# A change to a kernel

A Trainium2 kernel in raw Bass. Each change is traced through the code before it is run; then its result is given, and at the end why.

## The inputs

From the reference program:

~~~python
kernel_name = 'mk_adj_ffn_d2_adj_r2_a02c66'
~~~

The reference program's inputs, by name, type and shape:

~~~text
x: float32 [128, 64, 128]
adj: float32 [128, 64, 64]
L0_gnn_W: float32 [128, 128]
L0_gnn_a: float32 [256, 1]
L0_ffn_Wr: float32 [128, 8]
L0_ffn_W1s: float32 [128, 512]
L0_ffn_b1s: float32 [512]
L0_ffn_W2s: float32 [512, 128]
L0_ffn_b2s: float32 [128]
L0_ffn_W1p: float32 [8, 128, 512]
L0_ffn_b1p: float32 [8, 512]
L0_ffn_W2p: float32 [8, 512, 128]
L0_ffn_b2p: float32 [8, 128]
L1_gnn_W_t: float32 [128, 128]
L1_gnn_b_t: float32 [128]
L1_gnn_W_h: float32 [128, 128]
L1_gnn_theta: float32 [128, 128]
L1_ffn_Wg: float32 [128, 8]
L1_ffn_bg: float32 [8]
L1_ffn_W1: float32 [8, 128, 256]
L1_ffn_b1: float32 [8, 256]
L1_ffn_W2: float32 [8, 256, 128]
L1_ffn_b2: float32 [8, 128]
~~~

## The kernel

This version passes the check below. Parts that the changes do not touch are left out, as marked.

~~~python
from contextlib import ExitStack
import concourse.bass as bass
from concourse import mybir
F32 = mybir.dt.float32
F16 = mybir.dt.float16
ALU = mybir.AluOpType
ACT = mybir.ActivationFunctionType
AX_X = mybir.AxisListType.X
P = 128
D = 128
C = 4
BLK = C * P
E = 8
TOPS = 2
WSCALE = 256.0
ALPHA = 0.2
# ... lines 17 to 22 stand in the diff
):
    graphs, nodes, _ = x.shape
    gpt = P // nodes
    NB = graphs * nodes // BLK
    SH = W1s.shape[1] // P
    K0 = W1p.shape[2] // P
    K1 = W1.shape[2] // P
    A_SLOTS = SH + E * K0
    SLOTS = A_SLOTS + E * K1
    UNIT_LEN = [SH] + [K0] * E + [K1] * E
    UNITS = len(UNIT_LEN)
    A_UNITS = 1 + E
    UNIT_OF = [u for u, k in enumerate(UNIT_LEN) for _ in range(k)]
    FIRST = [sum(UNIT_LEN[:u]) for u in range(UNITS)]
    LAST = [sum(UNIT_LEN[:u + 1]) - 1 for u in range(UNITS)]
# ... lines 38 to 62 stand in the diff
    def in_blocks(eng, body):
        body(-1)
        body(0)
        body(1)
        with eng.Fori(2, NB - 1) as i:
            body(i)
        body(NB - 1)
# ... lines 70 to 77 stand in the diff
    def block_of(view, b):
        return view[b] if isinstance(b, int) else view[bass.ds(b, 1)].rearrange("b p c d -> (b p) c d")
    with ExitStack() as ctx:
        def sb(name, shape, dt=F32):
            return ctx.enter_context(nc.sbuf_tensor(name, shape, dt))
        def sem(name):
            return ctx.enter_context(nc.semaphore(name))
        ps_h = [ctx.enter_context(nc.psum_tensor(f"ps_h{k}", [P, BLK], F32)) for k in range(2)]
        ps_y = [ctx.enter_context(nc.psum_tensor(f"ps_y{k}", [P, BLK], F32)) for k in range(2)]
        s0, s1, s2, s3 = (ctx.enter_context(nc.psum_tensor(f"ps_s{k}", [P, BLK], F32)) for k in range(4))
        w1h = sb("w1h", [P, SLOTS, P], F16)
# ... lines 89 to 94 stand in the diff
        gat_w = sb("gat_w", [P, D])
        theta_w = sb("theta_w", [P, D])
        wh_w = sb("wh_w", [P, D])
        wt_w = sb("wt_w", [P, D])
# ... lines 99 to 101 left out
        ROWS = SLOTS + UNITS + 3
        A_ROW = SLOTS + UNITS
        rows = sb("rows", [ROWS, P])
        cols = sb("cols", [P, ROWS])
        b2x = sb("b2x", [P, UNITS])
        bt_half = sb("bt_half", [P, 1])
        gat_wT = sb("gat_wT", [P, D])
# ... lines 109 to 117 left out
        x_in = sb("x_in", [P, C, D])
# ... lines 119 to 122 left out
        xn_a = sb("xn_a", [P, C, D])
# ... lines 124 to 131 left out
        x1n = sb("x1n", [P, C, D])
        x1 = sb("x1", [P, C, D])
        adj_b = sb("adj_b", [P, C, nodes])
        st_b = sb("st_b", [P, C, 6])
        mv_b = sb("mv_b", [P, C, 2])
        rs_b = sb("rs_b", [P, 2, C])
        dg_b = sb("dg_b", [P, 3, C])
        an_b = sb("an_b", [P, C, P])
        at_b = sb("at_b", [P, BLK])
        xn_b = sb("xn_b", [P, C, D])
        xt_b = sb("xt_b", [P, BLK])
        f_b = sb("f_b", [P, C, D])
        tg_b = sb("tg_b", [P, BLK])
        het_b = sb("het_b", [P, BLK])
        d_b = sb("d_b", [P, BLK])
        o_b = sb("o_b", [P, BLK])
        x2 = sb("x2", [P, C, D])
        x3 = sb("x3", [P, C, D])
        x4 = sb("x4", [P, C, D])
# ... lines 151 to 171 left out
                    sem(f"{s}{n}") for s in ("stats", "rstd", "xn", "tr", "hi", "lo", "logits"))
# ... lines 173 to 176 left out
        gates = [Gate(0), Gate(1)]
        scaled = sb("scaled", [P, BLK])
        h32 = [sb(f"h32_{k}", [P, BLK]) for k in range(H_SLOTS)]
        hhi = [sb(f"hhi_{k}", [P, BLK], F16) for k in range(H_SLOTS)]
        hlo = [sb(f"hlo_{k}", [P, BLK], F16) for k in range(H_SLOTS)]
# ... lines 182 to 190 left out
        x_landed, adja_landed, adjb_landed, stored = sem("x_landed"), sem("adja_landed"), sem("adjb_landed"), sem("stored")
# ... lines 192 to 194 left out
        b_stats, b_rstd, b_xn, b_tr, b_xt, b_deg, b_norm, b_adjn = (sem(n) for n in (
            "b_stats", "b_rstd", "b_xn", "b_tr", "b_xt", "b_deg", "b_norm", "b_adjn"))
        b_f, b_fn, b_atr, b_at, b_gate, b_tanh, b_het, b_hets, b_hom, b_mix, b_exp, b_elu, b_otr, x3_made = (
            sem(n) for n in ("b_f", "b_fn", "b_atr", "b_at", "b_gate", "b_tanh", "b_het", "b_hets", "b_hom",
                             "b_mix", "b_exp", "b_elu", "b_otr", "x3_made"))
        x2_made, x4_made = sem("x2_made"), sem("x4_made")
        up = sem("up")
        gelu = sem("gelu")
        low = sem("low")
        down = sem("down")
        evac = sem("evac")
        summed = sem("summed")
        SMALL = 15
        CONSTS = 7 + E
        STATS, SOFT, TOP, X1N, MIX = 2 * C, 8, 13, C + 1, 4
# ... lines 210 to 213 left out
        def _(sp):
            for dst, src in (
                (gat_w[:], gat_W), (theta_w[:], theta), (wh_w[:], W_h), (wt_w[:], W_t),
                (gate_f[:, 0], Wr), (gate_f[:, 1], Wg),
                (rows[0:SH], b1s.rearrange("(k p) -> k p", p=P)),
                (rows[SH:A_SLOTS], b1p.rearrange("e (k p) -> (e k) p", p=P)),
                (rows[A_SLOTS:SLOTS], b1.rearrange("e (k p) -> (e k) p", p=P)),
                (rows[SLOTS:SLOTS + 1], b2s.rearrange("(k p) -> k p", p=P)),
                (rows[SLOTS + 1:SLOTS + 1 + E], b2p), (rows[SLOTS + 1 + E:SLOTS + UNITS], b2),
# ... lines 223 to 225 left out
            ):
                sp.dma_start(dst, src).then_inc(small_in, 16)
            def weight_pieces():
                for n in range(2 * PIECES):
                    p, second = n // 2, n % 2
                    if n >= STAGES:
                        sp.wait_ge(w_lo, n - STAGES + 1)
                    if p == 0:
                        src = W2s.rearrange("(k p) d -> p k d", p=P) if second else W1s.rearrange("d (k p) -> d k p", p=P)
                        sp.dma_start(stage[n % STAGES][:], src).then_inc(stage_in[n % STAGES], 16)
                    elif p <= E:
                        src = (W2p[p - 1].rearrange("(k p) d -> p k d", p=P) if second
                               else W1p[p - 1].rearrange("d (k p) -> d k p", p=P))
                        sp.dma_start(stage[n % STAGES][:], src).then_inc(stage_in[n % STAGES], 16)
                    else:
                        e = (p - 1 - E) * (C // K1)
                        for j in range(C // K1):
                            src = (W2[e + j].rearrange("(k p) d -> p k d", p=P) if second
                                   else W1[e + j].rearrange("d (k p) -> d k p", p=P))
                            sp.dma_start(stage[n % STAGES][:, j * K1:(j + 1) * K1], src)\
                              .then_inc(stage_in[n % STAGES], 16)
            def masks_out(i, db, g):
                sp.wait_ge(g.mask_row, count(i, 1, db, 1))
                sp.dma_start(g.dram, g.mt[:]).then_inc(g.row_out, 16)
                sp.wait_ge(g.row_out, count(i, 16, db, 16))
                for k in range(E // 2):
                    src = g.dram[2 * k * C:2 * (k + 1) * C].rearrange("(u r) p -> u (r p)", u=1)
# ... lines 253 to 279 stand in the diff
            pool.memset(ident[:], 0.0).then_inc(consts, 1)
            pool.memset(ones[:], 1.0).then_inc(consts, 1)
            pool.memset(neg_half[:], -0.5).then_inc(consts, 1)
# ... lines 283 to 291 left out
            def rstd(i, db, mv, rs, stats, done):
                pool.wait_ge(stats, count(i, STATS, db, STATS))
                pool.tensor_tensor(rs[:, 0, :], mv[:, :, 1], eps[:, 0, :], ALU.add).then_inc(done, 1)
                pool.wait_ge(done, count(i, 2, db, 1))
                pool.tensor_tensor(rs[:, 1, :], rs[:, 0, :], neg_half[:], ALU.pow).then_inc(done, 1)
            def adj_norm(i, db):
                pool.wait_ge(b_deg, count(i, 1, db, 1))
                pool.tensor_tensor(dg_b[:, 1, :], dg_b[:, 0, :], eps[:, 1, :], ALU.add).then_inc(b_norm, 1)
                pool.wait_ge(b_norm, count(i, 2, db, 1))
                pool.tensor_tensor(dg_b[:, 2, :], dg_b[:, 1, :], neg_half[:], ALU.pow).then_inc(b_norm, 1)
                pool.wait_ge(b_norm, count(i, 2, db, 2))
                need(pool, b_at, count(i, 1, db, 0))
                for h in range(gpt):
                    ps = slice(h * nodes, (h + 1) * nodes)
                    pool.tensor_tensor(an_b[ps, :, ps], adj_b[ps, :, :], bcast(dg_b[ps, 2, :], nodes),
# ... lines 307 to 322 stand in the diff
            def weight_piece(n):
                p = n // 2
                hi = (w2h if n % 2 else w1h)[:, C * p:C * p + C, :]
                halves = 1 if p <= E else C // K1
                before = sum(16 * (1 if m // 2 <= E else C // K1) for m in range(n % STAGES, n, STAGES))
                act.wait_ge(stage_in[n % STAGES], before + 16 * halves)
                act.activation(hi, stage[n % STAGES][:], ACT.Copy, scale=WSCALE).then_inc(w_hi, 1)
            def setup():
                act.wait_ge(small_in, 16 * SMALL)
                act.activation(gate_h[:], gate_f[:], ACT.Copy, scale=WSCALE).then_inc(gate_hi, 1)
            def copy_out(i, db, dst, src, ready, done, free=None):
                act.wait_ge(ready, count(i, 1, db, 1))
                if free is not None:
                    need(act, *free)
                act.activation(dst, src, ACT.Copy).then_inc(done, 1)
            def gate_tanh(i, db, g):
                act.wait_ge(g.top, count(i, TOP, db, TOP))
                act.activation(g.th[:], g.m[:, 4, :], ACT.Tanh, scale=0.5).then_inc(g.tanh, 1)
            def mask_rows(i, db, g, units_before):
                need(act, evac, units_before)
                act.wait_ge(g.mask_tr, count(i, 1, db, 1))
                need(act, g.row_out, count(i, 16, db, 0))
# ... lines 345 to 396 stand in the diff
                        weight_piece(s)
            in_blocks(act, iteration)
        @block.vector
        def _(dve):
            def weight_piece(n):
# ... lines 402 to 407 stand in the diff
                dve.memset(pr_a[:], 0.0).then_inc(zeroed, 1)
                dve.wait_ge(zeroed, 1)
                dve.wait_ge(gate_hi, 1)
                dve.scalar_tensor_tensor(gate_l[:], gate_f[:], WSCALE, gate_h[:], ALU.mult,
                                         ALU.subtract).then_inc(setup_dve, 1)
                dve.wait_ge(setup_pe, 1)
                dve.tensor_copy(cols[:], s3[:, 0:ROWS]).then_inc(setup_dve, 1)
                dve.tensor_copy(gat_wT[:], s2[:, 0:D]).then_inc(setup_dve, 1)
                dve.wait_ge(setup_dve, 3)
                dve.tensor_scalar(b2x[:], cols[:, SLOTS:SLOTS + UNITS], WSCALE, None, ALU.mult).then_inc(setup_dve, 1)
                dve.tensor_scalar(bt_half[:], cols[:, A_ROW + 2:A_ROW + 3], 0.5, None, ALU.mult).then_inc(setup_dve, 1)
                dve.wait_ge(setup_pe, 2)
                dve.tensor_copy(wa[:], s2[:, 0:2]).then_inc(setup_dve, 1)
                dve.wait_ge(setup_dve, 6)
                dve.tensor_copy(wa2_rep[:], wa[:, 1:2].to_broadcast([P, P])).then_inc(setup_dve, 1)
            def stats(i, db, src, st, mv, done):
                for c in range(C):
                    dve.bn_stats(st[:, c, :], src[:, c, :]).then_inc(done, 1)
                for c in range(C):
                    if c == 0:
                        dve.wait_ge(done, count(i, STATS, db, C))
                        dve.memset(carrier[:], 0.0)
                    dve.bn_aggr(mv[:, c, :], st[:, c, :]).then_inc(done, 1)
            def normed(i, db, dst, src, mv, rs, rstd, done):
                dve.wait_ge(rstd, count(i, 2, db, 2))
                for c in range(C):
                    ins = dve.tensor_scalar(dst[:, c, :], src[:, c, :], mv[:, c, 0:1], rs[:, 1, c:c + 1],
                                            ALU.subtract, ALU.mult)
                ins.then_inc(done, 1)
            def softmax_logits(i, db):
# ... lines 438 to 442 left out
                for h in range(gpt):
                    ps = slice(h * nodes, (h + 1) * nodes)
                    dve.tensor_reduce(s1c[ps, 1, :], s2j[ps, :, h, :], AX_X, ALU.max).then_inc(a_soft, 1)
                dve.wait_ge(a_soft, at(3))
                for h in range(gpt):
                    ps = slice(h * nodes, (h + 1) * nodes)
                    ins = dve.tensor_tensor(u_a[ps], s2j[ps, :, h, :], bcast(s1c[ps, 0, :], nodes), ALU.add)
                ins.then_inc(a_soft, 1)
                dve.tensor_tensor(s1c[:, 2, :], s1c[:, 0, :], s1c[:, 1, :], ALU.add).then_inc(a_soft, 1)
                dve.wait_ge(a_soft, at(5))
                dve.scalar_tensor_tensor(s1c[:, 3, :], s1c[:, 2, :], ALPHA, s1c[:, 2, :], ALU.mult, ALU.max)\
                   .then_inc(a_soft, 1)
                dve.scalar_tensor_tensor(u_a[:], u_a[:], ALPHA, u_a[:], ALU.mult, ALU.max).then_inc(a_soft, 1)
                dve.wait_ge(a_soft, at(7))
                dve.tensor_tensor(u_a[:], u_a[:], bcast(s1c[:, 3, :], nodes), ALU.subtract).then_inc(a_soft, 1)
            def softmax_numerators(i, db):
                dve.wait_ge(a_exp, count(i, 1, db, 1))
                dve.wait_ge(adja_landed, count(i, 16, db, 16))
                for h in range(gpt):
                    ps = slice(h * nodes, (h + 1) * nodes)
                    ins = dve.scalar_tensor_tensor(pr_a[ps, :, ps], adj_a[ps], 1.0e-6, e_a[ps], ALU.add, ALU.mult)
                ins.then_inc(a_prob, 1)
            def add_attention(i, db):
# ... lines 466 to 468 left out
                for c in range(C):
                    dve.scalar_tensor_tensor(x1n[:, c, :], s1[:, c * D:(c + 1) * D], rr_a[:, c:c + 1], x_in[:, c, :],
                                             ALU.mult, ALU.add).then_inc(a_x1n, 1)
            def low_parts(i, db, g, bank):
                dve.wait_ge(g.hi_s, count(i, 1, db, 1))
                dve.tensor_tensor(g.lo[:], bank[:], g.hi[:], ALU.subtract).then_inc(g.lo_s, 1)
            def top_two(i, db, g, bank):
# ... lines 476 to 480 left out
                if g is gates[0]:
                    dve.tensor_scalar(g.lg[:], logits, 1.0 / WSCALE, None, ALU.mult).then_inc(g.top, 1)
                else:
                    dve.scalar_tensor_tensor(g.lg[:], logits, 1.0 / WSCALE,
                                             bg_b[:].unsqueeze(1).to_broadcast([P, C, E]), ALU.mult,
                                             ALU.add).then_inc(g.top, 1)
                n = 1
                for k, src in enumerate((g.lg, g.lg2)):
                    dve.wait_ge(g.top, at(n))
                    dve.tensor_reduce(g.m[:, 2 * k, :], src[:], AX_X, ALU.max).then_inc(g.top, 1)
# ... lines 491 to 493 left out
                    dve.tensor_tensor(g.q[:, 2 * k + 1], g.q[:, 2 * k], ramp_b, ALU.mult).then_inc(g.top, 1)
                    dve.wait_ge(g.top, at(n + 3))
                    dve.tensor_reduce(g.m[:, 2 * k + 1, :], g.q[:, 2 * k + 1], AX_X, ALU.max).then_inc(g.top, 1)
# ... lines 497 to 500 left out
                    if k == 0:
                        dve.wait_ge(g.top, at(n))
                        dve.scalar_tensor_tensor(g.lg2[:], g.one[:, 0], NOT_AGAIN, g.lg[:], ALU.mult, ALU.add)\
# ... lines 504 to 506 left out
                dve.tensor_tensor(g.m[:, 4, :], g.m[:, 2, :], g.m[:, 0, :], ALU.subtract).then_inc(g.top, 1)
            def masks(i, db, g):
                if g is gates[0]:
                    dve.wait_ge(g.tanh, count(i, 1, db, 1))
                    dve.tensor_scalar(g.w[:, 0, :], g.th[:], -0.5, 0.5, ALU.mult, ALU.add).then_inc(g.mask_d, 1)
                    dve.tensor_scalar(g.w[:, 1, :], g.th[:], 0.5, 0.5, ALU.mult, ALU.add).then_inc(g.mask_d, 1)
                    dve.wait_ge(g.mask_d, count(i, 5, db, 2))
                    for k in range(TOPS):
                        dve.tensor_tensor(g.q[:, k], g.one[:, k], bcast(g.w[:, k, :], E), ALU.mult)\
                           .then_inc(g.mask_d, 1)
                    dve.wait_ge(g.mask_d, count(i, 5, db, 4))
                    a, b = g.q[:, 0], g.q[:, 1]
                else:
# ... lines 520 to 640 stand in the diff
            def transposes(bank, src):
                for c in range(C):
                    ins = pe.transpose(bank[:, c * P:(c + 1) * P], src[:, c * P:(c + 1) * P], ident[:])
                return ins
            def flat(t):
                return t[:].rearrange("p c d -> p (c d)")
            def setup():
                pe.wait_ge(consts, CONSTS)
                pe.wait_ge(small_in, 16 * SMALL)
                pe.transpose(s3[:, 0:ROWS], rows[:], ident[0:ROWS, 0:ROWS])
                pe.transpose(s2[:, 0:D], gat_w[:], ident[:]).then_inc(setup_pe, 1)
                pe.wait_ge(setup_dve, 3)
                pe.matmul(s2[:, 0:2], gat_wT[:], cols[:, A_ROW:A_ROW + 2], start=True, stop=True).then_inc(setup_pe, 1)
            def up_product(i, s):
                g = gates[0] if s < A_SLOTS else gates[1]
                if s == 0 or s == A_SLOTS:
# ... lines 657 to 677 stand in the diff
                    o = bank[:, c * E:(c + 1) * E]
                    t = slice(c * P, (c + 1) * P)
                    pe.matmul(o, g.hi[:, t], gate_h[:, n, :], start=True, stop=False)
                    pe.matmul(o, g.hi[:, t], gate_l[:, n, :], start=False, stop=False)
                    ins = pe.matmul(o, g.lo[:, t], gate_h[:, n, :], start=False, stop=True)
                ins.then_inc(g.logits, 1)
            def mask_transpose(i, db, g, bank):
# ... lines 685 to 751 stand in the diff
                                t = slice(c * P, (c + 1) * P)
                                pe.matmul(s0[:, c:c + 1], pt_a[:, t], ones[:, 0:1], start=True, stop=True)
                            for c in range(C):
# ... lines 755 to 780 stand in the diff
          "L1_gnn_theta", "L1_ffn_Wg", "L1_ffn_bg", "L1_ffn_W1", "L1_ffn_b1", "L1_ffn_W2", "L1_ffn_b2"]
def kernel(**inputs):
# ... lines 783 to 795 left out
~~~

## The check

Each version is built for the chip and then run in the instruction-level simulator with its race detector on. The run must end, and the outputs must be finite and agree with the reference within bounds. A version can fail by a data race, a semaphore race, a deadlock, NaN or inf, wrong values, a read of memory that it has not written, or a refusal by the build. The simulator fills memory that was never written with NaN and refuses most reads of bytes that still belong to an earlier tile.

## Change 1, to the kernel above

~~~diff
--- before.py
+++ after.py
@@ -17,6 +17,7 @@
 NOT_AGAIN = -1.0e30
 H_SLOTS = 4
 LAG = 3
+WHOLE = (5, 15, 25, 33, 43)
 def mk_adj_ffn_kernel(
     nc, x, adj, gat_W, gat_a, Wr, W1s, b1s, W2s, b2s, W1p, b1p, W2p, b2p,
     W_t, b_t, W_h, theta, Wg, bg, W1, b1, W2, b2, out,
@@ -38,25 +39,24 @@
     assert gpt == 2 and A_SLOTS % H_SLOTS == 0 and SLOTS % H_SLOTS == 0 and SH == K0
     def count(i, per_block, db, n):
         return per_block * i + (per_block * db + n)
-    def chunks(i, s):
-        if isinstance(i, int) and i == 0:
-            return s
-        if isinstance(i, int) and i == NB:
-            return A_SLOTS + SLOTS * (NB - 1) + s - A_SLOTS
-        return SLOTS * i + (A_SLOTS - SLOTS + s)
-    def units(i, u):
-        if isinstance(i, int) and i == 0:
-            return u
-        if isinstance(i, int) and i == NB:
-            return A_UNITS + UNITS * (NB - 1) + u - A_UNITS
-        return UNITS * i + (A_UNITS - UNITS + u)
-    def sums(i, u):
-        n = max(u - 1, 0) - (1 if u > A_UNITS else 0)
-        if isinstance(i, int) and i == 0:
-            return n
-        if isinstance(i, int) and i == NB:
-            return E + (2 * E - 1) * (NB - 1) + n - E
-        return (2 * E - 1) * i + (E - (2 * E - 1) + n)
+    def before(i, n, in_layer0, in_all, back=0):
+        if isinstance(i, int):
+            i, back = i - back, 0
+            if i == 0:
+                return n
+            if i == NB:
+                n -= in_layer0
+        return in_all * i + (in_layer0 - in_all + n - in_all * back)
+    def chunks(i, s, back=0):
+        return before(i, s, A_SLOTS, SLOTS, back)
+    def lows(i, s, back=0):
+        def split(n):
+            return n - sum(w < n for w in WHOLE)
+        return before(i, split(s), split(A_SLOTS), split(SLOTS), back)
+    def units(i, u, back=0):
+        return before(i, u, A_UNITS, UNITS, back)
+    def sums(i, u, back=0):
+        return before(i, max(u - 1, 0) - (1 if u > A_UNITS else 0), E, 2 * E - 1, back)
     def need(eng, sem, value):
         if not isinstance(value, int) or value > 0:
             eng.wait_ge(sem, value)
@@ -70,8 +70,8 @@
         body(NB)
     def has(i):
         if not isinstance(i, int):
-            return True, True, True
-        return 0 <= i < NB, 1 <= i <= NB, i + 1 < NB
+            return True, True, True, True
+        return 0 <= i < NB, 1 <= i <= NB, i + 1 < NB, 2 <= i <= NB
     x_v = x.rearrange("(b c g) n d -> b (g n) c d", c=C, g=gpt)
     out_v = out.rearrange("(b c g) n d -> b (g n) c d", c=C, g=gpt)
     adj_v = adj.rearrange("(b c g) n m -> b (g n) c m", c=C, g=gpt)
@@ -89,6 +89,7 @@
         w1l = sb("w1l", [P, SLOTS, P], F16)
         w2h = sb("w2h", [P, SLOTS, P], F16)
         w2l = sb("w2l", [P, SLOTS, P], F16)
+        w2f = sb("w2f", [P, len(WHOLE), P])
         PIECES = SLOTS // C
         STAGES = 8
         stage = [sb(f"stage{k}", [P, C, P]) for k in range(STAGES)]
@@ -253,27 +254,30 @@
                     sp.dma_start(g.mb[:, 2 * k:2 * k + 2, :].rearrange("p e t -> p (e t)"),
                                  src.to_broadcast([P, 2 * BLK])).then_inc(g.mb_in[k], 16)
             def iteration(i):
-                experts0, layer1, next0 = has(i)
+                experts0, layer1, next0, last1 = has(i)
                 if next0:
                     src_x, src_a = block_of(x_v, i + 1), block_of(adj_v, i + 1)
                     need(sp, a_x1n, count(i, X1N, 1, 0))
                     sp.dma_start(x_in[:], src_x).then_inc(x_landed, 16)
                     sp.dma_start(adj_a[:], src_a).then_inc(adja_landed, 16)
-                if layer1:
-                    src_b = block_of(adj_v, i - 1)
-                    need(sp, b_adjn, count(i, 2, -1, 0))
+                if experts0:
+                    src_b = block_of(adj_v, i)
+                    need(sp, b_adjn, count(i, 2, 0, 0))
                     sp.dma_start(adj_b[:], src_b).then_inc(adjb_landed, 16)
+                if last1:
+                    store(i, -2)
                 if isinstance(i, int) and i == -1:
                     weight_pieces()
                 if layer1:
                     masks_out(i, -1, gates[1])
                 if next0:
                     masks_out(i, 1, gates[0])
-                if layer1:
-                    dst = block_of(out_v, i - 1)
-                    sp.wait_ge(x4_made, count(i, 1, -1, 1))
-                    sp.dma_start(dst, x4[:]).then_inc(stored, 16)
+            def store(i, db):
+                dst = block_of(out_v, i + db)
+                sp.wait_ge(x4_made, count(i, 1, db, 1))
+                sp.dma_start(dst, x4[:]).then_inc(stored, 16)
             in_blocks(sp, iteration)
+            store(NB, -1)
             sp.wait_ge(stored, 16 * NB)
         @block.gpsimd
         def _(pool):
@@ -307,16 +311,16 @@
                                        ALU.mult).then_inc(b_adjn, 1)
                     pool.wait_ge(b_adjn, count(i, 2, db, h + 1))
             def iteration(i):
-                experts0, layer1, next0 = has(i)
-                if layer1:
-                    rstd(i, -1, mv_b, rs_b, b_stats, b_rstd)
-                    adj_norm(i, -1)
+                experts0, layer1, next0, last1 = has(i)
                 if next0:
                     rstd(i, 1, mv_a, rs_a, a_stats, a_rstd)
                 if layer1:
                     rstd(i, -1, gates[1].mv, gates[1].rs, gates[1].stats, gates[1].rstd)
                 if next0:
                     rstd(i, 1, gates[0].mv, gates[0].rs, gates[0].stats, gates[0].rstd)
+                if experts0:
+                    rstd(i, 0, mv_b, rs_b, b_stats, b_rstd)
+                    adj_norm(i, 0)
             in_blocks(pool, iteration)
         @block.scalar
         def _(act):
@@ -345,52 +349,54 @@
                 act.activation(g.mt[:], (s1 if g is gates[0] else s3)[0:E * C, 0:P], ACT.Copy,
                                scale=1.0 / WSCALE).then_inc(g.mask_row, 1)
             def iteration(i):
-                experts0, layer1, next0 = has(i)
+                experts0, layer1, next0, last1 = has(i)
                 for s in range(SLOTS):
+                    if layer1:
+                        if s == 2:
+                            copy_out(i, -1, at_b[:], s2[:], b_atr, b_at)
+                        if s == 3:
+                            act.wait_ge(b_gate, count(i, 1, -1, 1))
+                            act.activation(tg_b[:], s3[:], ACT.Tanh, bias=bt_half[:, 0:1], scale=0.5)\
+                               .then_inc(b_tanh, 1)
+                        if s == 7:
+                            copy_out(i, -1, het_b[:], s2[:], b_het, b_hets)
+                        if s == 12:
+                            act.wait_ge(b_mix, count(i, MIX, -1, MIX))
+                            act.activation(d_b[:], d_b[:], ACT.Exp).then_inc(b_exp, 1)
+                        if s == 23:
+                            copy_out(i, -1, gates[1].hi[:], s2[:], gates[1].tr, gates[1].hi_s)
+                        if s == 30:
+                            mask_rows(i, -1, gates[1], units(i, 0) if experts0 else units(i, A_UNITS))
                     if next0:
-                        if s == 8:
+                        if s == 5:
                             copy_out(i, 1, xt_a[:], s0[:], a_tr, a_xt)
-                        if s == 14:
+                        if s == 10:
                             copy_out(i, 1, wh_a[:], s1[:], a_wh, a_whs)
-                        if s == 15:
+                        if s == 12:
                             act.wait_ge(a_soft, count(i, SOFT, 1, SOFT))
                             act.activation(e_a[:], u_a[:], ACT.Exp).then_inc(a_exp, 1)
-                        if s == 20:
+                        if s == 16:
                             copy_out(i, 1, pt_a[:], s0[:], a_ptr, a_pt)
-                        if s == 37:
+                        if s == 38:
                             if experts0:
                                 act.wait_ge(up, chunks(i, A_SLOTS))
                             copy_out(i, 1, gates[0].hi[:], s0[:], gates[0].tr, gates[0].hi_s)
-                        if s == 42:
+                        if s == 43:
                             gate_tanh(i, 1, gates[0])
-                        if s == 46:
+                        if s == 47:
                             mask_rows(i, 1, gates[0], units(i, A_UNITS) if experts0 else 0)
-                    if layer1:
-                        if s == 5:
-                            copy_out(i, -1, xt_b[:], s2[:], b_tr, b_xt)
-                        if s == 9:
-                            copy_out(i, -1, at_b[:], s2[:], b_atr, b_at)
-                        if s == 10:
-                            act.wait_ge(b_gate, count(i, 1, -1, 1))
-                            act.activation(tg_b[:], s3[:], ACT.Tanh, bias=bt_half[:, 0:1], scale=0.5)\
-                               .then_inc(b_tanh, 1)
-                        if s == 12:
-                            copy_out(i, -1, het_b[:], s2[:], b_het, b_hets)
-                        if s == 15:
-                            act.wait_ge(b_mix, count(i, MIX, -1, MIX))
-                            act.activation(d_b[:], d_b[:], ACT.Exp).then_inc(b_exp, 1)
-                        if s == 24:
-                            copy_out(i, -1, gates[1].hi[:], s2[:], gates[1].tr, gates[1].hi_s)
-                        if s == 31:
-                            mask_rows(i, -1, gates[1], units(i, 0) if experts0 else units(i, A_UNITS))
+                    if experts0 and s == 49:
+                        copy_out(i, 0, xt_b[:], s2[:], b_tr, b_xt)
                     if (experts0 and s < A_SLOTS) or (layer1 and s >= A_SLOTS):
                         k = s % H_SLOTS
                         act.wait_ge(up, chunks(i, s + 1))
                         need(act, down, chunks(i, s + 1) - H_SLOTS)
-                        act.activation(h32[k][:], ps_h[s % 2][:], ACT.Gelu, bias=cols[:, s:s + 1],
-                                       scale=1.0 / WSCALE).then_inc(gelu, 1)
-                        act.activation(hhi[k][:], ps_h[s % 2][:], ACT.Gelu, bias=cols[:, s:s + 1],
-                                       scale=1.0 / WSCALE).then_inc(gelu, 1)
+                        ins = act.activation(h32[k][:], ps_h[s % 2][:], ACT.Gelu, bias=cols[:, s:s + 1],
+                                             scale=1.0 / WSCALE)
+                        if s not in WHOLE:
+                            ins = act.activation(hhi[k][:], ps_h[s % 2][:], ACT.Gelu, bias=cols[:, s:s + 1],
+                                                 scale=1.0 / WSCALE)
+                        ins.then_inc(gelu, 1)
                     if isinstance(i, int) and i == -1 and s < 2 * PIECES:
                         if s == 0:
                             setup()
@@ -402,6 +408,9 @@
                 p = n // 2
                 hi, lo = ((w2h, w2l) if n % 2 else (w1h, w1l))
                 dve.wait_ge(w_hi, n + 1)
+                for j, w in enumerate(WHOLE):
+                    if n % 2 and w // C == p:
+                        dve.tensor_scalar(w2f[:, j, :], stage[n % STAGES][:, w % C, :], WSCALE, None, ALU.mult)
                 dve.scalar_tensor_tensor(lo[:, C * p:C * p + C, :], stage[n % STAGES][:], WSCALE,
                                          hi[:, C * p:C * p + C, :], ALU.mult, ALU.subtract).then_inc(w_lo, 1)
             def setup():
@@ -520,121 +529,127 @@
                     a, b = g.one[:, 0], g.one[:, 1]
                     dve.wait_ge(g.top, count(i, TOP, db, TOP))
                 dve.tensor_tensor(g.mask[:].rearrange("p e c -> p c e"), a, b, ALU.add).then_inc(g.mask_d, 1)
-            def unit_out(i, u):
+            def unit_out(i, u, back=0):
                 g = gates[0] if u < A_UNITS else gates[1]
-                dve.wait_ge(down, chunks(i, LAST[u] + 1))
+                dve.wait_ge(down, chunks(i, LAST[u] + 1, back))
                 y = ps_y[u % 2]
                 if u == 0:
                     dve.tensor_scalar(g.acc[:], y[:], b2x[:, 0:1], 1.0 / WSCALE, ALU.add, ALU.mult).then_inc(evac, 1)
                     return
                 e = (u - 1) % E
                 if e % 2 == 0:
-                    dve.wait_ge(g.mb_in[e // 2], count(i, 16, 0 if u < A_UNITS else -1, 16))
+                    dve.wait_ge(g.mb_in[e // 2], count(i, 16, 0 if u < A_UNITS else -1 - back, 16))
                 dst = g.acc if u == A_UNITS else scaled
                 if dst is scaled:
-                    need(dve, summed, sums(i, u))
+                    need(dve, summed, sums(i, u, back))
                 dve.scalar_tensor_tensor(dst[:], y[:], b2x[:, u:u + 1], g.mb[:, e, :], ALU.add, ALU.mult)\
                    .then_inc(evac, 1)
                 if u != A_UNITS:
-                    dve.wait_ge(evac, units(i, u + 1))
+                    dve.wait_ge(evac, units(i, u + 1, back))
                     dve.tensor_tensor(g.acc[:], g.acc[:], scaled[:], ALU.add).then_inc(summed, 1)
+            def finish(i, db):
+                dve.wait_ge(gates[1].acc_tr, count(i, 1, db, 1))
+                need(dve, stored, count(i, 16, db, 0))
+                dve.tensor_tensor(x4[:], s2[:].rearrange("p (c d) -> p c d", c=C), x3[:], ALU.add)\
+                   .then_inc(x4_made, 1)
             def iteration(i):
-                experts0, layer1, next0 = has(i)
+                experts0, layer1, next0, last1 = has(i)
                 for s in range(SLOTS):
                     if isinstance(i, int) and i == -1 and s == 0:
                         setup()
                     if layer1:
                         if s == 0:
-                            dve.wait_ge(x2_made, count(i, 1, -1, 1))
-                            stats(i, -1, x2, st_b, mv_b, b_stats)
-                            dve.wait_ge(adjb_landed, count(i, 16, -1, 16))
-                            dve.tensor_reduce(dg_b[:, 0, :], adj_b[:], AX_X, ALU.add).then_inc(b_deg, 1)
-                        if s == 2:
-                            normed(i, -1, xn_b, x2, mv_b, rs_b, b_rstd, b_xn)
-                        if s == 8:
                             dve.wait_ge(b_f, count(i, 1, -1, 1))
                             dve.wait_ge(b_norm, count(i, 2, -1, 2))
                             dve.tensor_tensor(f_b[:], s3[:].rearrange("p (c d) -> p c d", c=C),
                                               bcast(dg_b[:, 2, :], D), ALU.mult).then_inc(b_fn, 1)
-                        if s == 14:
+                        if s == 8:
                             dve.wait_ge(b_hom, count(i, 1, -1, 1))
                             dve.wait_ge(b_hets, count(i, 1, -1, 1))
                             dve.tensor_tensor(d_b[:], s3[:], het_b[:], ALU.subtract).then_inc(b_mix, 1)
                             dve.wait_ge(b_mix, count(i, MIX, -1, 1))
                             dve.scalar_tensor_tensor(d_b[:], tg_b[:], 1.0, d_b[:], ALU.add, ALU.mult).then_inc(b_mix, 1)
+                        if s == 9:
                             dve.wait_ge(b_mix, count(i, MIX, -1, 2))
                             dve.scalar_tensor_tensor(o_b[:], d_b[:], 0.5, het_b[:], ALU.mult, ALU.add).then_inc(b_mix, 1)
                             dve.wait_ge(b_mix, count(i, MIX, -1, 3))
                             dve.tensor_scalar(d_b[:], o_b[:], 0.0, None, ALU.min).then_inc(b_mix, 1)
-                        if s == 16:
+                        if s == 13:
                             dve.wait_ge(b_exp, count(i, 1, -1, 1))
                             dve.scalar_tensor_tensor(o_b[:], o_b[:], 0.0, d_b[:], ALU.max, ALU.add).then_inc(b_elu, 1)
-                        if s == 19:
+                        if s == 17:
                             dve.wait_ge(b_otr, count(i, 1, -1, 1))
                             dve.scalar_tensor_tensor(x3[:], s2[:].rearrange("p (c d) -> p c d", c=C), -1.0, x2[:],
                                                      ALU.add, ALU.add).then_inc(x3_made, 1)
-                        if s == 20:
+                        if s == 18:
                             dve.wait_ge(x3_made, count(i, 1, -1, 1))
                             stats(i, -1, x3, gates[1].st, gates[1].mv, gates[1].stats)
-                        if s == 22:
+                        if s == 20:
                             normed(i, -1, gates[1].xn, x3, gates[1].mv, gates[1].rs, gates[1].rstd, gates[1].xn_s)
-                        if s == 24:
+                        if s == 23:
                             low_parts(i, -1, gates[1], s2)
                         if s == 26:
                             top_two(i, -1, gates[1], s3)
-                        if s == 27:
+                        if s == 28:
                             masks(i, -1, gates[1])
                     if next0:
-                        if s == 3:
+                        if s == 0:
                             dve.wait_ge(x_landed, count(i, 16, 1, 16))
                             stats(i, 1, x_in, st_a, mv_a, a_stats)
-                        if s == 5:
+                        if s == 2:
                             normed(i, 1, xn_a, x_in, mv_a, rs_a, a_rstd, a_xn)
-                        if s == 12:
+                        if s == 8:
                             softmax_logits(i, 1)
-                        if s == 17:
+                        if s == 13:
                             softmax_numerators(i, 1)
-                        if s == 23:
+                        if s == 19:
                             add_attention(i, 1)
-                        if s == 30:
+                        if s == 21:
                             dve.wait_ge(a_x1n, count(i, X1N, 1, X1N))
                             stats(i, 1, x1n, gates[0].st, gates[0].mv, gates[0].stats)
-                        if s == 32:
+                        if s == 24:
                             normed(i, 1, gates[0].xn, x1n, gates[0].mv, gates[0].rs, gates[0].rstd, gates[0].xn_s)
-                        if s == 37:
+                        if s == 38:
                             low_parts(i, 1, gates[0], s0)
-                        if s == 40:
+                        if s == 41:
                             top_two(i, 1, gates[0], s1)
-                        if s == 43:
+                        if s == 44:
                             masks(i, 1, gates[0])
-                    if (experts0 and s < A_SLOTS) or (layer1 and s >= A_SLOTS):
-                        k = s % H_SLOTS
-                        dve.wait_ge(gelu, 2 * chunks(i, s + 1))
-                        dve.tensor_tensor(hlo[k][:], h32[k][:], hhi[k][:], ALU.subtract).then_inc(low, 1)
-                    for u in range(UNITS):
-                        if LAST[u] + LAG == s and (experts0 if u < A_UNITS else layer1):
-                            unit_out(i, u)
                     if s == 42:
                         if experts0:
                             dve.wait_ge(gates[0].acc_tr, count(i, 1, 0, 1))
                             dve.tensor_tensor(x2[:], s2[:].rearrange("p (c d) -> p c d", c=C), x1[:], ALU.add)\
                                .then_inc(x2_made, 1)
+                    if s == 43:
+                        if experts0:
+                            dve.wait_ge(x2_made, count(i, 1, 0, 1))
+                            stats(i, 0, x2, st_b, mv_b, b_stats)
+                            dve.wait_ge(adjb_landed, count(i, 16, 0, 16))
+                            dve.tensor_reduce(dg_b[:, 0, :], adj_b[:], AX_X, ALU.add).then_inc(b_deg, 1)
                         if next0:
-                            if experts0:
-                                dve.wait_ge(x2_made, count(i, 1, 0, 1))
-                            else:
+                            if not experts0:
                                 dve.wait_ge(a_x1n, count(i, X1N, 1, X1N))
                             dve.tensor_copy(x1[:], x1n[:]).then_inc(x1_made, 1)
+                    if experts0 and s == 46:
+                        normed(i, 0, xn_b, x2, mv_b, rs_b, b_rstd, b_xn)
+                    if ((experts0 and s < A_SLOTS) or (layer1 and s >= A_SLOTS)) and s not in WHOLE:
+                        k = s % H_SLOTS
+                        dve.wait_ge(gelu, chunks(i, s + 1))
+                        dve.tensor_tensor(hlo[k][:], h32[k][:], hhi[k][:], ALU.subtract).then_inc(low, 1)
+                    for u in range(UNITS):
+                        if LAST[u] + LAG == s and (experts0 if u < A_UNITS else layer1):
+                            unit_out(i, u)
+                        if LAST[u] + LAG == s + SLOTS and last1:
+                            unit_out(i, u, 1)
+                    if last1 and s == 5:
+                        finish(i, -2)
                     if isinstance(i, int) and i == -1 and s < 2 * PIECES:
                         weight_piece(s)
-                if layer1:
+                if isinstance(i, int) and i == NB:
                     for u in range(UNITS):
                         if LAST[u] + LAG >= SLOTS:
                             unit_out(i, u)
-                    dve.wait_ge(gates[1].acc_tr, count(i, 1, -1, 1))
-                    need(dve, stored, count(i, 16, -1, 0))
-                    dve.tensor_tensor(x4[:], s2[:].rearrange("p (c d) -> p c d", c=C), x3[:], ALU.add)\
-                       .then_inc(x4_made, 1)
+                    finish(i, -1)
             in_blocks(dve, iteration)
         @block.tensor
         def _(pe):
@@ -657,21 +672,26 @@
                     pe.wait_ge(g.lo_s, count(i, 1, 0 if s == 0 else -1, 1))
                 if isinstance(i, int) and i <= 1:
                     pe.wait_ge(w_lo, min(2 * (s // C + 1), 2 * PIECES))
-                need(pe, gelu, 2 * (chunks(i, s - 1)))
+                need(pe, gelu, chunks(i, s) - 1)
                 h = ps_h[s % 2]
                 pe.matmul(h[:], w1h[:, s, :], g.hi[:], start=True, stop=False)
                 pe.matmul(h[:], w1l[:, s, :], g.hi[:], start=False, stop=False)
                 pe.matmul(h[:], w1h[:, s, :], g.lo[:], start=False, stop=True).then_inc(up, 1)
-            def down_product(i, s):
+            def down_product(i, s, back=0):
                 u = UNIT_OF[s]
                 k = s % H_SLOTS
                 y = ps_y[u % 2]
-                if s == FIRST[u]:
-                    need(pe, evac, units(i, 0) if u == 0 else units(i, u) - 1)
-                pe.wait_ge(low, chunks(i, s + 1))
-                pe.matmul(y[:], w2h[:, s, :], hhi[k][:], start=(s == FIRST[u]), stop=False)
+                first, last = s == FIRST[u], s == LAST[u]
+                if first:
+                    need(pe, evac, units(i, 0, back) if u == 0 else units(i, u, back) - 1)
+                if s in WHOLE:
+                    pe.wait_ge(gelu, chunks(i, s + 1, back))
+                    pe.matmul(y[:], w2f[:, WHOLE.index(s), :], h32[k][:], start=first, stop=last).then_inc(down, 1)
+                    return
+                pe.wait_ge(low, lows(i, s + 1, back))
+                pe.matmul(y[:], w2h[:, s, :], hhi[k][:], start=first, stop=False)
                 pe.matmul(y[:], w2l[:, s, :], hhi[k][:], start=False, stop=False)
-                pe.matmul(y[:], w2h[:, s, :], hlo[k][:], start=False, stop=(s == LAST[u])).then_inc(down, 1)
+                pe.matmul(y[:], w2h[:, s, :], hlo[k][:], start=False, stop=last).then_inc(down, 1)
             def logits(i, db, g, n, bank):
                 pe.wait_ge(g.lo_s, count(i, 1, db, 1))
                 for c in range(C):
@@ -685,67 +705,65 @@
                 pe.wait_ge(g.mask_d, count(i, 5 if g is gates[0] else 1, db, 5 if g is gates[0] else 1))
                 pe.transpose(bank[0:E * C, 0:P], g.mask[:].rearrange("p e c -> p (e c)"), ident[:])\
                   .then_inc(g.mask_tr, 1)
+            def acc_transpose(i, db):
+                pe.wait_ge(summed, sums(i, UNITS, -1 - db))
+                transposes(s2, gates[1].acc).then_inc(gates[1].acc_tr, 1)
             def iteration(i):
-                experts0, layer1, next0 = has(i)
+                experts0, layer1, next0, last1 = has(i)
                 if isinstance(i, int) and i == -1:
                     setup()
                 for s in range(SLOTS):
                     if layer1:
-                        if s == 4:
-                            pe.wait_ge(b_xn, count(i, 1, -1, 1))
-                            transposes(s2, flat(xn_b)).then_inc(b_tr, 1)
-                        if s == 6:
-                            pe.wait_ge(b_xt, count(i, 1, -1, 1))
-                            for c in range(C):
-                                ins = pe.matmul(s3[:, c * D:(c + 1) * D], xt_b[:, c * P:(c + 1) * P], theta_w[:],
-                                                start=True, stop=True)
-                            ins.then_inc(b_f, 1)
-                        if s == 8:
+                        if s == 1:
                             pe.wait_ge(b_adjn, count(i, 2, -1, 2))
                             transposes(s2, flat(an_b)).then_inc(b_atr, 1)
-                        if s == 9:
+                        if s == 2:
                             pe.wait_ge(b_fn, count(i, 1, -1, 1))
                             pe.matmul(s3[:], wt_w[:], xt_b[:], start=True, stop=True).then_inc(b_gate, 1)
-                        if s == 11:
+                        if s == 4 and last1:
+                            acc_transpose(i, -2)
+                        if s == 6:
+                            if last1:
+                                pe.wait_ge(x4_made, count(i, 1, -2, 1))
                             pe.wait_ge(b_at, count(i, 1, -1, 1))
                             pe.matmul(s2[:], wh_w[:], xt_b[:], start=True, stop=True).then_inc(b_het, 1)
-                        if s == 12:
+                        if s == 7:
                             pe.wait_ge(b_tanh, count(i, 1, -1, 1))
                             for c in range(C):
                                 t = slice(c * P, (c + 1) * P)
                                 ins = pe.matmul(s3[:, t], f_b[:, c, :], at_b[:, t], start=True, stop=True)
                             ins.then_inc(b_hom, 1)
-                        if s == 18:
+                        if s == 15:
                             pe.wait_ge(b_elu, count(i, 1, -1, 1))
                             transposes(s2, o_b).then_inc(b_otr, 1)
-                        if s == 23:
+                        if s == 22:
                             pe.wait_ge(gates[1].xn_s, count(i, 1, -1, 1))
                             transposes(s2, flat(gates[1].xn)).then_inc(gates[1].tr, 1)
                         if s == 25:
                             logits(i, -1, gates[1], 1, s3)
-                        if s == 30:
+                        if s == 29:
                             mask_transpose(i, -1, gates[1], s3)
                     if next0:
-                        if s == 7:
+                        if s == 4:
                             pe.wait_ge(a_xn, count(i, 1, 1, 1))
                             transposes(s0, flat(xn_a)).then_inc(a_tr, 1)
-                        if s == 10:
+                        if s == 7:
                             pe.wait_ge(a_xt, count(i, 1, 1, 1))
                             if isinstance(i, int) and i == -1:
                                 pe.wait_ge(setup_dve, 7)
                             for c in range(C):
                                 pe.matmul(s1[:, c:c + 1], xt_a[:, c * P:(c + 1) * P], wa[:, 0:1], start=True, stop=True)
                             pe.matmul(s0[:], wa2_rep[:], xt_a[:], start=True, stop=True).then_inc(a_s, 1)
-                        if s == 13:
+                        if s == 9:
                             pe.wait_ge(a_soft, count(i, SOFT, 1, 1))
                             for c in range(C):
                                 ins = pe.matmul(s1[:, c * D:(c + 1) * D], xt_a[:, c * P:(c + 1) * P], gat_w[:],
                                                 start=True, stop=True)
                             ins.then_inc(a_wh, 1)
-                        if s == 19:
+                        if s == 15:
                             pe.wait_ge(a_prob, count(i, 1, 1, 1))
                             transposes(s0, flat(pr_a)).then_inc(a_ptr, 1)
-                        if s == 22:
+                        if s == 18:
                             pe.wait_ge(a_pt, count(i, 1, 1, 1))
                             pe.wait_ge(a_whs, count(i, 1, 1, 1))
                             for c in range(C):
@@ -755,26 +773,37 @@
                                 t = slice(c * P, (c + 1) * P)
                                 ins = pe.matmul(s1[:, t], pt_a[:, t], wh_a[:, t], start=True, stop=True)
                             ins.then_inc(a_out, 1)
-                        if s == 34:
+                        if s == 36:
                             pe.wait_ge(gates[0].xn_s, count(i, 1, 1, 1))
                             transposes(s0, flat(gates[0].xn)).then_inc(gates[0].tr, 1)
-                        if s == 39:
+                        if s == 40:
                             logits(i, 1, gates[0], 0, s1)
-                        if s == 45:
+                        if s == 46:
                             mask_transpose(i, 1, gates[0], s1)
-                    if experts0 and s == 41:
-                        pe.wait_ge(summed, sums(i, A_UNITS))
-                        transposes(s2, gates[0].acc).then_inc(gates[0].acc_tr, 1)
+                    if experts0:
+                        if s == 41:
+                            pe.wait_ge(summed, sums(i, A_UNITS))
+                            transposes(s2, gates[0].acc).then_inc(gates[0].acc_tr, 1)
+                        if s == 48:
+                            pe.wait_ge(b_xn, count(i, 1, 0, 1))
+                            transposes(s2, flat(xn_b)).then_inc(b_tr, 1)
+                        if s == 50:
+                            pe.wait_ge(b_xt, count(i, 1, 0, 1))
+                            for c in range(C):
+                                ins = pe.matmul(s3[:, c * D:(c + 1) * D], xt_b[:, c * P:(c + 1) * P], theta_w[:],
+                                                start=True, stop=True)
+                            ins.then_inc(b_f, 1)
                     if (experts0 and s < A_SLOTS) or (layer1 and s >= A_SLOTS):
                         up_product(i, s)
                     t = s - LAG
                     if t >= 0 and ((experts0 and t < A_SLOTS) or (layer1 and t >= A_SLOTS)):
                         down_product(i, t)
-                if layer1:
+                    if t < 0 and last1:
+                        down_product(i, t + SLOTS, 1)
+                if isinstance(i, int) and i == NB:
                     for t in range(SLOTS - LAG, SLOTS):
                         down_product(i, t)
-                    pe.wait_ge(summed, sums(i, UNITS))
-                    transposes(s2, gates[1].acc).then_inc(gates[1].acc_tr, 1)
+                    acc_transpose(i, -1)
             in_blocks(pe, iteration)
 _NAMES = ["x", "adj", "L0_gnn_W", "L0_gnn_a", "L0_ffn_Wr", "L0_ffn_W1s", "L0_ffn_b1s", "L0_ffn_W2s", "L0_ffn_b2s",
           "L0_ffn_W1p", "L0_ffn_b1p", "L0_ffn_W2p", "L0_ffn_b2p", "L1_gnn_W_t", "L1_gnn_b_t", "L1_gnn_W_h",
~~~

### Trace

Step 1. The hunks, in order.
- `WHOLE = (5, 15, 25, 33, 43)` is added. `before` now serves `chunks`, `lows`, `units` and `sums`, with a `back` argument.
- `has` gains `last1`, which is true for 2 <= i <= NB.
- `w2f` is new: [P, 5, P] fp32, 2560 bytes per partition.
- SP: the `adj_b` load moves to block i, and the store becomes `store(i, -2)` plus `store(NB, -1)` at the end.
- Pool: `rstd` and `adj_norm` for layer 1 move to the end with db 0.
- ACT: steps are renumbered, there is one `gelu` increment per chunk, and `hhi` is skipped for WHOLE.
- DVE: `w2f` is written in `weight_piece`. `unit_out` takes `back`, `finish` runs at s=5 of the next trip, and the b-stats run at s=43 to 46.
- PE: `down_product` gets `back` and a fp32 branch, `acc_transpose` runs at s=4, and the b-transposes and theta product move to s=48 and 50. The banks involved are s0 to s3, ps_y and ps_h.

Step 2. Sizes. `SH == K0` and multiples of four fit K0=4, so A_SLOTS=36. The steps s=49 and 50 and `C // K1` fit K1=2, so SLOTS=52, UNITS=17 and A_UNITS=9. `LAST[15]`=49 and `LAST[16]`=51. The SBUF total cannot be formed, because allocations are left out; the growth is 2560 bytes.

Step 3. Counts. `chunks(0,s)`=s. `chunks(1,s)`=52+(36-52+s)=36+s. `chunks(NB,s)`=52(NB-1)+36+(s-36). With back=1 the value equals that of trip i-1. `lows` uses split(36)=32 and split(52)=47, which matches the DVE skipping 4 and then 5 slots. For u=15, `sums` gives 13 within the trip: eight for layer 0 plus units 10 to 14. All agree.

Step 4. Hidden buffers. Does `need(pe, gelu, chunks(i, s) - 1)` protect ps_h? It covers slot s-2, the same bank, and at i=NB, s=36 it covers slot 50. ACT waits for `down` through slot s-4 before it rewrites `h32[k]`. A WHOLE slot's `down` comes from the matmul that reads `h32`, so reuse is safe. For the other slots `hhi` follows `h32` on ACT, a strict FIFO, and carries the increment.

Step 5. Who writes `w2f` before its first read? Piece n=2p+1 satisfies `n % 2 and w // C == p`: slot 5 is piece 1 column 1, and slot 43 is piece 10 column 3. The write precedes the `w_lo` increment on DVE, and PE waits `w_lo` >= `min(2 * (s // C + 1), ...)` for trips i <= 1. Both matmul operands are fp32 in SBUF and the output is the fp32 bank `ps_y`. Slots 15 and 43 are LAST and pass `stop=last`; no WHOLE slot is FIRST. The scale of 256 matches the other weights.

Step 6. Carried units. In trip i, PE issues down 49, 50 and 51 of trip i-1 at s=0, 1 and 2, and DVE evacuates u15 at s=0 and u16 at s=2. u0 starts at s=3 and waits for `units(i,0)`, which includes u16 of the same ps_y bank. The `mb_in` wait for u15 is 16(i-1), the previous trip's value. `gates[1].acc` is next rewritten at s=40, after DVE waited `acc_tr` at s=5.

Step 7. Waits around a middle trip. The chain is b_f (PE 50), b_fn (DVE 0), b_gate (PE 2), tanh (ACT 3). PE 4 waits for u16's sum (DVE 2), `finish` is at DVE 5, and PE 6 waits x4_made. Then het is at ACT 7, mix at DVE 8 and 9, exp at ACT 12, elu at DVE 13 and o transpose at PE 15. Layer 0's steps sit in matching order, and Pool's four calls follow DVE's stats order 0, 18, 21, 43. SP loads x before `store(i, -2)`. No cycle appears.

Step 8. Bank s3: theta at s=50 follows `b_xt`, which ACT raises after its `mask_rows` read at s=30. The gate product waits b_fn, the hom product waits b_tanh, and the logits wait lo_s, which follows the DVE read at s=8. s0 and s1 are rewritten only after a_xt, a_soft, a_prob, a_pt with a_whs, xn_s, lo_s and mask_d. The edge inside `softmax_logits` lies in left-out lines.

Step 9. Bank s2 has a new writer. At s=1 PE runs `transposes(s2, flat(an_b)).then_inc(b_atr, 1)`. At s=2 ACT runs `copy_out(i, -1, at_b[:], s2[:], b_atr, b_at)`. At s=4 `acc_transpose(i, -2)` overwrites all of s2 and waits only for `summed`; PE waits `b_at` at s=6. Is the ACT read finished by s=4?

In a middle trip it is, by an indirect path. DVE at s=2 first waits `gelu` for slot 2, which ACT raises after the at_b copy, and only then runs `unit_out(i, 16, 1)`, whose `summed` PE awaits.

Step 10. The same path at i=NB. `has(NB)` gives experts0 False, layer1 True, last1 True. The gelu step on ACT and the hlo step on DVE both need `experts0 and s < A_SLOTS` or s >= 36, so slot 2 has neither. DVE at s=2 goes straight to u16 of trip NB-1, which waits for `down` of slot 51 and its own `evac`, then increments `summed`. That `down` needs `low` of an older slot.

PE between s=1 and s=4 waits b_fn (DVE s=0, from b_f and b_norm, both raised from trip NB-1), that `low`, and `summed`. None of these comes after ACT's copy of s2 in trip NB. So PE's write at s=4 and ACT's read of the same bank and partitions have no order. The PSUM page of the Trainium skill says two engines on one bank and quadrant collide and must be guarded by semaphore.

Step 11. Remaining s2 uses in the slot loop. s=6 waits x4_made and b_at; s=15 waits b_elu, behind b_hets; s=22 waits xn_s; s=41 follows lo_s at 25; s=48 waits b_xn after DVE read s2 at 42; s=1 follows b_xt at 50. At i=1, last1 is False and s=4 is skipped. Only the last trip is open.

Step 12. `adj_b` reloads after `b_adjn` reaches 2i, `an_b` is rewritten after `b_at` reaches i, and x4 waits `stored`. These hold.

Step 13. Weighing. Counts, waits and operands hold, and no hang is found. The one fault is the unordered pair on s2 in trip NB. In time the copy would probably finish first, since a matmul, three more and two DVE operations intervene, so wrong values are unlikely. A detector that goes by ordering should report it. The forecast is a data race, with some doubt in case the detector sees only accesses that really overlap.

Verdict before the run: it fails with a data race (chance of passing: 24 in 100).

### Result

The version failed with a data race.

~~~text
PsumBankConflict: PSUM bank conflict (core 0): PE WRITE(ps_s2) and the earlier Activation READ(ps_s2) both use PSUM bank 6, partitions 0-31, and nothing orders them: the earlier instruction is Activation instruction #1799 and engine PE is only synchronized with Activation instructions through #1798.
Prior Instruction I-1453 : ACT Activation wait:S[b_atr]>=16 out=[dt.float32@at_b_set:[[512, 128], [1, 512]]] in=[dt.float32@ps_s2_set:[[512, 128], [1, 512]], 0, 1, 0] func=ActivationFunctionType.Copy  update:S[b_at]++1
Current Instruction I-5617 :  PE Matmult wait:S[summed]>=233 out=[dt.float32@ps_s2_set:[[512, 128], [1, 128]]] in=[dt.float32@ident_set:[[128, 128], [1, 128]], dt.float32@acc1_set:[[512, 128], [1, 128]]] start_tensor_calc=True stop_tensor_calc=True is_transpose=True tile_size=(128, 128) tile_position=(0, 0) 
~~~

## Trying a fix

Step 10 found this pair: Activation #1799 is the `at_b` copy of trip NB, waiting `b_atr` >= 16, and PE's write, waiting `summed` >= 233, is the first transpose of `acc_transpose(i, -2)`. A wait on `b_at` must precede that write, at s=4.

~~~diff
--- before.py
+++ after.py
@@ -722,4 +722,5 @@
                             pe.matmul(s3[:], wt_w[:], xt_b[:], start=True, stop=True).then_inc(b_gate, 1)
                         if s == 4 and last1:
+                            pe.wait_ge(b_at, count(i, 1, -1, 1))
                             acc_transpose(i, -2)
                         if s == 6:
~~~

The wait demands `b_at` >= i, which ACT raises only when its read of s2 in trip i is complete, so the write follows it in trip NB too. ACT needs only PE's transpose at s=1 and earlier slots, so no cycle forms. The wait at s=6 stays for i=1. No count or buffer changes. What remains is a second fault hidden behind the first, perhaps in left-out lines; the other printed reuses of s2, s3 and `ps_y` appear ordered. Chance of passing: 87 in 100.

The patched version passed the check.

The pass confirms that the missing order on s2 was what the detector reported, and no second fault shows; the patched version was not run on a chip. The patch cures the fault and keeps the whole change. In middle trips the new wait repeats an order already present; only the last trip gives up an overlap of copy and transpose. At i=1 the wait at s=4 is skipped; the `b_at` wait at s=6 then states directly an order that PE's `gelu` wait at slot 5, which covers slots through 3, already carries.

## Why change 1 failed

The PSUM page of the Trainium skill gives the rule: two engines on one bank and quadrant must be guarded by semaphore, since hardware neither arbitrates nor stalls. If they overlapped on a chip, it would raise `PSUM_COLLISION` and the read could return wrong data; whether they would was not run. Before the change, `gates[1].acc` was transposed after the slot loop, past PE's `b_at` wait at s=11.

The trace in hindsight. The forecast was right, and by the real cause. Step 10 decided it, by rerunning step 9's indirect path at i=NB.

Step 13 undercounts in "a matmul, three more": between the two s2 transposes PE issues seven matmuls, three for slot 50, the gate product and three for slot 51.

Step 10's list of PE waits omits `evac`, needed at slot 50 because `FIRST[16]` is 50. It reaches only unit 14, evacuated in trip NB-1, so the finding stands.

The result settles step 13's doubt: the detector objects to missing order. Step 8 left the edge inside `softmax_logits` open, in left-out lines; the patched version passed with those lines as they were.

To carry over. When a PSUM write is carried into the next trip of a software pipeline, trace its order against the other engine's read in the last trip too, where the guarded steps that carried an indirect order may be absent.
